# A change to a kernel

A Trainium2 kernel in raw Bass. Each change is traced through the code before it is run; then its result is given, and at the end why.

## The inputs

From the reference program:

~~~python
kernel_name = 'mk_macaron_d2_jaxref_r8_c2bab6'
~~~

The reference program's inputs, by name, type and shape:

~~~text
L0_attn_x: float32 [4, 1024, 128]
L0_attn_qkv_w: float32 [384, 128]
L0_attn_qkv_b: float32 [384]
L0_attn_proj_w: float32 [128, 128]
L0_attn_proj_b: float32 [128]
L0_ffn_W_r: float32 [128, 128]
L0_ffn_W_k: float32 [128, 128]
L0_ffn_W_v: float32 [128, 128]
L0_ffn_mu_r: float32 [128]
L0_ffn_mu_k: float32 [128]
L1_attn_Wq: float32 [128, 128]
L1_attn_bq: float32 [128]
L1_attn_Wk: float32 [128, 128]
L1_attn_bk: float32 [128]
L1_attn_Wv: float32 [128, 128]
L1_attn_bv: float32 [128]
L1_attn_Wo: float32 [128, 128]
L1_attn_bo: float32 [128]
L1_ffn_norm_scale: float32 [128]
L1_ffn_w_router: float32 [8, 128]
L1_ffn_w_up: float32 [8, 512, 128]
L1_ffn_w_down: float32 [8, 128, 256]
~~~

## The kernel

This version passes the check below. Parts that the changes do not touch are left out, as marked.

~~~python
from contextlib import ExitStack
from itertools import chain
import numpy as np
import concourse.bass as bass
from concourse import mybir
F32 = mybir.dt.float32
BF16 = mybir.dt.bfloat16
I32 = mybir.dt.int32
U32 = mybir.dt.uint32
ALU = mybir.AluOpType
ACT_FN = mybir.ActivationFunctionType
AX_X = mybir.AxisListType.X
P = 128
BATCH, SEQ, DIM = 4, 1024, 128
TOKENS = BATCH * SEQ
TILES = TOKENS // P
TPB = SEQ // P
BANK = 512
TPG = BANK // P
GROUPS = TILES // TPG
HEADS, HD = 16, 8
EXPERTS, TOPK, HIDDEN = 8, 2, 256
LN_EPS, RMS_EPS = 1e-5, 1e-6
SLOT_TILES = TOKENS * TOPK // P + EXPERTS - 1
SLOTS = SLOT_TILES * P
EXPERT_COLS = 2 * HIDDEN + HIDDEN // P * DIM
Q_PARTS = (0, 0, 1, 1, 0, 2)
K_PARTS = (0, 1, 0, 1, 2, 0)
QK_ROWS = len(Q_PARTS) * HD
MAX_ROWS = 2
MAX_SCORE = 60.0
STACK = 64
PAIRS = HEADS // 2
HEADS_PER_GROUP = 4
class Step:
    def __init__(self, issue):
        self.issue, self.raises = issue, []
    def then_inc(self, sem, by):
        self.raises.append((sem, by))
class Queue:
    def __init__(self):
        self.steps, self.registers = [], {}
    def put(self, issue):
        self.steps.append(Step(issue))
        return self.steps[-1]
    def issue_all(self, engine):
        for step in self.steps:
            instruction = step.issue(engine)
            for sem, by in step.raises:
                instruction.then_inc(sem, by)
    def only_if(self, flag, body):
        def issue(engine):
            with engine.If(engine.value_load(flag, min_val=0, max_val=1) != 0):
                body.issue_all(engine)
        self.put(issue)
    def wait_ge(self, *a):
        return self.put(lambda e: e.wait_ge(*a))
    def dma_start(self, *a, **k):
        return self.put(lambda e: e.dma_start(*a, **k))
    def indirect_dma_start(self, *a, **k):
        return self.put(lambda e: e.indirect_dma_start(*a, **k))
    def matmul(self, *a, **k):
        return self.put(lambda e: e.matmul(*a, **k))
    def load_offset(self, key, offset):
        def issue(e):
            self.registers[key] = e.value_load(offset, min_val=0, max_val=(EXPERTS - 1) * EXPERT_COLS)
        self.put(issue)
    def matmul_by_expert(self, out, stationary, moving, width, key, start=True, stop=True):
        return self.put(lambda e: e.matmul(out, stationary, moving[:, bass.ds(self.registers[key], width)],
                                           start=start, stop=stop))
    def transpose(self, *a, **k):
        return self.put(lambda e: e.transpose(*a, **k))
    def activation(self, *a, **k):
        return self.put(lambda e: e.activation(*a, **k))
    def memset(self, *a, **k):
        return self.put(lambda e: e.memset(*a, **k))
    def tensor_copy(self, *a, **k):
        return self.put(lambda e: e.tensor_copy(*a, **k))
    def tensor_scalar(self, *a, **k):
        return self.put(lambda e: e.tensor_scalar(*a, **k))
    def tensor_tensor(self, *a, **k):
        return self.put(lambda e: e.tensor_tensor(*a, **k))
    def scalar_tensor_tensor(self, *a, **k):
        return self.put(lambda e: e.scalar_tensor_tensor(*a, **k))
    def tensor_tensor_scan(self, *a, **k):
        return self.put(lambda e: e.tensor_tensor_scan(*a, **k))
    def tensor_reduce(self, *a, **k):
        return self.put(lambda e: e.tensor_reduce(*a, **k))
    def reciprocal(self, *a, **k):
        return self.put(lambda e: e.reciprocal(*a, **k))
    def bn_stats(self, *a, **k):
        return self.put(lambda e: e.bn_stats(*a, **k))
    def bn_aggr(self, *a, **k):
        return self.put(lambda e: e.bn_aggr(*a, **k))
class Program:
    def __init__(self, nc):
        self.sbuf_tensor, self.psum_tensor = nc.sbuf_tensor, nc.psum_tensor
        self.semaphore, self.dram_tensor = nc.semaphore, nc.dram_tensor
        self.tensor, self.vector, self.scalar, self.gpsimd, self.sync = (Queue() for _ in range(5))
    def build(self, nc):
        with nc.Block() as block:
            block.tensor(self.tensor.issue_all)
            block.vector(self.vector.issue_all)
            block.scalar(self.scalar.issue_all)
            block.gpsimd(self.gpsimd.issue_all)
            block.sync(self.sync.issue_all)
class Signal:
    def __init__(self, nc, ctx, name):
        self.sem, self.count, self.name = ctx.enter_context(nc.semaphore(name)), 0, name
    def after(self, instruction, by=1):
        instruction.then_inc(self.sem, by)
        self.count += by
        return (self, self.count)
def wait(engine, *marks):
    for mark in marks:
        if mark is not None:
            engine.wait_ge(mark[0].sem, mark[1])
class Ring:
    def __init__(self, banks):
        self.banks, self.free, self.n = list(banks), [None] * len(banks), -1
    def take(self):
        self.n = (self.n + 1) % len(self.banks)
        return self.n, self.banks[self.n], self.free[self.n]
    def narrow(self, engine, other, banks):
        wait(engine, *self.free)
        wait(other, *self.free)
        self.banks, self.free, self.n = list(banks), [None] * len(banks), -1
class Stage:
    def __init__(self, core, name):
        self.core, self.nc, self.name, self.ctx = core, core.nc, name, ExitStack()
        ctx = core.ctx
        self.pe = Signal(self.nc, ctx, f"{name}_pe")
        self.dve = Signal(self.nc, ctx, f"{name}_dve")
        self.act = Signal(self.nc, ctx, f"{name}_act")
        self.pool = Signal(self.nc, ctx, f"{name}_pool")
        self.dmas = []
    def sbuf(self, name, shape, dtype=F32):
        return self.ctx.enter_context(self.nc.sbuf_tensor(f"{self.name}_{name}", shape, dtype))
    def dma_signal(self, name):
        s = Signal(self.nc, self.core.ctx, f"{self.name}_{name}")
        self.dmas.append(s)
        return s
    def close(self):
        for engine in self.core.engines:
            for s in (self.pe, self.dve, self.act, self.pool, *self.dmas):
                if s.count:
                    wait(engine, (s, s.count))
        self.ctx.close()
PRODUCT, LONG_PRODUCT, OTHER = "uses the tensor engine", "fills the time of two such pieces", "uses others only"
class Side:
    def __init__(self):
        self.work = []
        self.rest = 0
    def add(self, work, first=False):
        one = [work, next(work)]
        self.work.insert(0 if first else len(self.work), one)
        return one
    def piece(self, one):
        try:
            one[1] = next(one[0])
        except StopIteration:
            self.work.remove(one)
    def run(self):
        products = 0
        for one in self.work[:2]:
            kind = one[1]
            if kind != OTHER:
                products += 1
                if self.rest or products > 1:
                    continue
            self.piece(one)
            if kind == LONG_PRODUCT:
                self.rest = 2
        self.rest = max(0, self.rest - 1)
    def finish(self, one):
        while one in self.work:
            self.piece(one)
    def finish_all(self):
        while self.work:
            self.finish(self.work[0])
class Core:
    def __init__(self, nc, ctx):
        self.nc, self.ctx = nc, ctx
        self.engines = (nc.tensor, nc.vector, nc.scalar, nc.gpsimd, nc.sync)
    def sbuf(self, name, shape, dtype=F32):
        return self.ctx.enter_context(self.nc.sbuf_tensor(name, shape, dtype))
def take_statistics(core, st, group, ready):
    wait(core.nc.vector, ready)
    for t in range(group * TPG, (group + 1) * TPG):
        m = st.dve.after(core.nc.vector.bn_stats(out=core.stats[:, t, :], in_=core.x[:, t, :]))
    wait(core.nc.vector, m)
    for t in range(group * TPG, (group + 1) * TPG):
        st.dve.after(core.nc.vector.bn_aggr(out=core.moments[:, t, :], in_=core.stats[:, t, :]))
def norm_factors(core, st, with_rms=False):
    nc = core.nc
    V = nc.vector
    var, std, fix = (st.sbuf(f"ln_{k}", [P, TILES]) for k in ("var", "std", "fix"))
    st.rstd = st.sbuf("rstd", [P, TILES])
    def chained(instruction):
        m = st.dve.after(instruction)
        wait(V, m)
        return m
    def inverse_root(m, out):
        wait(nc.scalar, m)
        m = st.act.after(nc.scalar.activation(std[:, :], var[:, :], ACT_FN.Sqrt))
        wait(V, m)
        chained(V.reciprocal(out, std[:, :]))
        chained(V.tensor_tensor(fix[:, :], var[:, :], out, ALU.mult))
        chained(V.tensor_tensor(fix[:, :], fix[:, :], out, ALU.mult))
        chained(V.tensor_scalar(fix[:, :], fix[:, :], -0.5, 1.5, ALU.mult, ALU.add))
        return chained(V.tensor_tensor(out, out, fix[:, :], ALU.mult))
# ... lines 212 to 214 left out
        st.scale_rms = st.sbuf("rms_scale", [P, TILES])
# ... lines 216 to 220 left out
def normalised(core, st, group, out, factors_ready, free=None):
    V = core.nc.vector
    wait(V, factors_ready, free)
    for i in range(TPG):
        t = group * TPG + i
        m = st.dve.after(V.tensor_scalar(out[:, i, :], core.x[:, t, :], core.moments[:, t, 0:1], st.rstd[:, t:t + 1],
                                         ALU.subtract, ALU.mult))
    return m
def to_channels(core, st, ring, source, ready, out, engine):
    nc = core.nc
    slot, bank, free = ring.take()
    wait(nc.tensor, free, ready)
    for i in range(TPG):
        m = nc.tensor.transpose(core.ps[:, bank, i * P:(i + 1) * P], source[:, i, :], core.ident[:, :])
# ... lines 235 to 242 left out
def channel_mix(core, name, w, mu_r, mu_k):
    nc = core.nc
    T, V, A, G = nc.tensor, nc.vector, nc.scalar, nc.gpsimd
    st = Stage(core, name)
    ring = Ring(range(8))
    m_factors = norm_factors(core, st)
    xt = st.sbuf("xt", [P, BATCH, 1 + SEQ])
    m_zero = st.pool.after(G.memset(xt[:, :, 0:1], 0.0))
    rest = st.sbuf("rest", [P, 2])
# ... lines 252 to 259 left out
    NB = 2
# ... lines 261 to 265 left out
        slot, bank, free = ring.take()
# ... lines 267 to 279 left out
    def normalise(g):
        if g < GROUPS:
            m_xn[g] = normalised(core, st, g, xn[:, g % NB, :, :], m_factors, m_xn_read.get(g - NB))
    def turn(g):
        if g < GROUPS:
            b, at = g // 2, (g % 2) * BANK
            m_xn_read[g], m_xt[g] = to_channels(core, st, ring, xn[:, g % NB, :, :], m_xn[g],
                                                xt[:, b, 1 + at:1 + at + BANK], "act")
# ... lines 288 to 290 left out
    for g in range(GROUPS):
        b, at = g // 2, (g % 2) * BANK
        turn(g + 1)
        slot, bank, free = ring.take()
# ... lines 295 to 301 left out
        slot, bank, free = ring.take()
        wait(T, free)
        for i in range(TPG):
            o = core.ps[:, bank, i * P:(i + 1) * P]
            T.matmul(o, xt[:, b, 1 + at + i * P:1 + at + (i + 1) * P], mixed[:, 0, :], start=True, stop=False)
            m = T.matmul(o, xt[:, b, at + i * P:at + (i + 1) * P], mixed[:, 1, :], start=False, stop=True)
        m = st.pe.after(m)
        wait(A, m, m_value_free.get(g - NB))
# ... lines 310 to 319 left out
def project_group(core, st, ring, heads_out, ready, group, weights, bias_rows, scratch, scratch_free):
    nc = core.nc
    T, V = nc.tensor, nc.vector
    slot, bank, free = ring.take()
# ... lines 324 to 328 left out
    m = ring.free[slot] = st.dve.after(V.tensor_copy(scratch, core.ps[:, bank, :]))
    yield PRODUCT
    slot, bank, free = ring.take()
    wait(T, free, m)
    for i in range(TPG):
        m = T.matmul(core.ps[:, bank, i * P:(i + 1) * P], scratch[:, i * P:(i + 1) * P], weights, start=True, stop=True)
    m_scratch = m = st.pe.after(m)
    xg = core.x[:, group * TPG:(group + 1) * TPG, :]
# ... lines 337 to 340 left out
    m_added = st.pool.after(nc.gpsimd.tensor_tensor(xg, xg, bias_rows[:, None, :].broadcast_to([P, TPG, DIM]), ALU.add))
    return m_read, m_scratch, m_added
def load_stacks(core, signal, parts, qk, stack):
    for s in range(2):
        for row, part in enumerate(K_PARTS if qk else Q_PARTS):
            src = parts[qk, part].rearrange("(r s d) t -> s d r t", s=2, d=HD)[s]
            rows = slice(s * STACK + row * HD, s * STACK + (row + 1) * HD)
            m = signal.after(core.nc.sync.dma_start(stack[rows, s, :, :] if qk else stack[rows, :, :], src), 16)
    return m
def softmax_attention(core, w, dram):
    nc = core.nc
    T, V, A, G, S = nc.tensor, nc.vector, nc.scalar, nc.gpsimd, nc.sync
    st = Stage(core, "attn")
    VW = HD + 1
    HALVES = SEQ // BANK
    LAG, NP = 2, 3
    HEAD_GROUPS = HEADS // HEADS_PER_GROUP
    SCORE_BANKS, PV_BANK, AUX_BANKS = ((0, 1), (2, 3), (4, 5)), 6, (7,)
    qs = st.sbuf("q_stack", [P, 2, PAIRS, SEQ], BF16)
    ks = st.sbuf("k_stack", [P, 2, 2, PAIRS, SEQ], BF16)
    v = st.sbuf("v", [P, 2, TPB, HEADS, VW])
    probs = st.sbuf("probs", [P, NP, HEADS_PER_GROUP * BANK])
    xn = st.sbuf("xn", [P, TPG, DIM])
    xt = st.sbuf("xt", [P, SEQ])
    t_cos, t_sin = (st.sbuf(k, [P, BANK]) for k in ("t_cos", "t_sin"))
    roped, square = (st.sbuf(k, [P, 2, BANK]) for k in ("roped", "square"))
    parts = st.sbuf("parts", [P, 2, 3, BANK], BF16)
    k_norms = st.sbuf("k_norms", [P, HALVES])
    k_top, k_of = st.sbuf("k_top", [P, 1]), st.sbuf("k_of", [P, HEADS])
    q_norm = st.sbuf("q_norm", [P, TPB, HEADS])
    upper, lower, width, neg_max = (st.sbuf(k, [P, HEADS, TPB]) for k in ("upper", "lower", "width", "neg_max"))
    lowest = st.sbuf("lowest", [P, 1])
    wide = st.sbuf("wide", [P, BATCH], I32)
    half_max = st.sbuf("half_max", [P, HEADS, TPB, HALVES])
    max_parts = st.sbuf("max_parts", [P, 2, P], BF16)
# ... lines 376 to 383 left out
    m_factors = norm_factors(core, st)
    wait(V, core.m_rope)
    def blank_stacks(buffer):
        ones = float(np.frombuffer(np.array([0x3F80, 0x3F80], np.uint16).tobytes(), np.float32)[0])
        def fill(rows, stacks, value):
            m = st.pool.after(G.memset(stacks[rows].rearrange("p r t -> p (r t)").bitcast(F32), value))
            wait(G, m)
            return m
        fill(slice(0, P), qs[:, buffer, :, :], 0.0)
        for s in range(2):
            fill(slice((1 - s) * STACK, (2 - s) * STACK), ks[:, buffer, s, :, :], 0.0)
            m = fill(slice(s * STACK + 32, (s + 1) * STACK), ks[:, buffer, s, :, :], ones)
        return m
    m_blank = {0: blank_stacks(0)}
    ring = Ring(range(8))
    own_head = core.own_block[:, :].rearrange("p (h c) -> p h c", c=HD + 1)[:, :, 0]
    m_stack_free, m_v_free = [None, None], [None, None]
    m_stack, m_v, m_max, m_xt = {}, {}, {}, {}
    m_xn_read, m_xt_read, m_squared, m_parts_stored = {}, None, [None, None], [None, None]
    m_norms = None
    def rows_in(b):
        for half in range(HALVES):
            g = HALVES * b + half
            m = normalised(core, st, g, xn[:, :, :], m_factors, m_xn_read.get(g - 1))
            yield PRODUCT
            wait(V, m_xt_read)
            m_xn_read[g], m_xt[b, half] = to_channels(core, st, ring, xn[:, :, :], m,
                                                      xt[:, half * BANK:(half + 1) * BANK], "dve")
    def project(b):
        turns = [(qk, half) for qk in range(2) for half in range(HALVES)]
        m_rotated, m_square = {}, {}
        def rotate(i):
            nonlocal m_xt_read
            qk, half = turns[i]
            cols = slice(half * BANK, (half + 1) * BANK)
            for which in range(2):
                yield LONG_PRODUCT
                slot, bank, free = ring.take()
                wait(T, free, m_xt[b, half])
                m = m_xt_read = st.pe.after(T.matmul(core.ps[:, bank, :], w["qk"][:, 2 * qk + which, :], xt[:, cols],
                                                     start=True, stop=True))
                wait(V, m, m_rotated.get(i - 1))
                table, dst = ((core.cos, t_cos), (core.sin, t_sin))[which]
                m = ring.free[slot] = st.dve.after(V.scalar_tensor_tensor(
                    dst[:, :], core.ps[:, bank, :], w["qk_bias"][:, 2 * qk + which:2 * qk + which + 1],
                    table[:, cols], ALU.add, ALU.mult))
            wait(G, m)
            m_rotated[i] = st.pool.after(G.tensor_tensor(roped[:, i % 2, :], t_cos[:, :], t_sin[:, :], ALU.add))
        def split(i):
            qk, half = turns[i]
            cols = slice(half * BANK, (half + 1) * BANK)
            k = i % 2
            wait(V, m_rotated[i], m_squared[k])
            m = m_square[i] = st.dve.after(V.tensor_tensor(square[:, k, :], roped[:, k, :], roped[:, k, :], ALU.mult))
            wait(V, m, m_parts_stored[k])
            for part in range(3):
                m = st.dve.after(V.tensor_copy(parts[:, k, part, :], roped[:, k, :]))
                wait(V, m)
                if part < 2:
                    m = st.dve.after(V.tensor_tensor(roped[:, k, :], roped[:, k, :], parts[:, k, part, :], ALU.subtract))
                    wait(V, m)
            wait(S, m, m_stack.get(b - 2))
            m_parts_stored[k] = parts_dma[k].after(
                S.dma_start(dram["parts"][b % 2, qk, :, :, cols].rearrange("k p t -> p k t"), parts[:, k, :, :]), 16)
        def norms(i):
            nonlocal m_norms
            qk, half = turns[i]
            k = i % 2
            slot, bank, free = ring.take()
            wait(T, free, m_square[i])
            if qk:
                m = m_squared[k] = st.pe.after(T.matmul(core.ps[:, bank, :], core.same_head[:, :], square[:, k, :],
                                                        start=True, stop=True))
                wait(V, m, m_norms)
                m_norms = ring.free[slot] = st.dve.after(V.tensor_reduce(k_norms[:, half:half + 1],
                                                                        core.ps[:, bank, :], AX_X, ALU.max))
                return
            for j in range(TPG):
                m = T.matmul(core.ps[:, bank, j * HEADS:(j + 1) * HEADS], square[:, k, j * P:(j + 1) * P], own_head,
                             start=True, stop=True)
            m = m_squared[k] = st.pe.after(m)
            wait(V, m)
            m_norms = ring.free[slot] = st.dve.after(V.tensor_copy(
                q_norm[:, half * TPG:(half + 1) * TPG, :].rearrange("p t h -> p (t h)"),
                core.ps[:, bank, 0:TPG * HEADS]))
        yield from rotate(0)
        for i in range(len(turns)):
            if i + 1 < len(turns):
                yield from rotate(i + 1)
            yield OTHER
            split(i)
            yield LONG_PRODUCT if turns[i][0] else PRODUCT
            norms(i)
            if i % HALVES == HALVES - 1:
                fill_stacks(b, turns[i][0])
    def values(b):
        nonlocal m_xt_read
        wait(V, m_v_one)
        for half in range(HALVES):
            yield LONG_PRODUCT
            slot, bank, free = ring.take()
            wait(T, free, m_xt[b, half])
            for i in range(TPG):
                at = half * BANK + i * P
                m = T.matmul(core.ps[:, bank, i * P:(i + 1) * P], xt[:, at:at + P], w["v"], start=True, stop=True)
            m_xt_read = m = st.pe.after(m)
            wait(V, m, m_v_free[b % 2])
            m_v[b] = ring.free[slot] = st.dve.after(V.tensor_tensor(
                v[:, b % 2, half * TPG:(half + 1) * TPG, :, 0:HD],
                core.ps[:, bank, :].rearrange("p (t h d) -> p t h d", t=TPG, h=HEADS),
                w["v_bias"].rearrange("p (h d) -> p h d", h=HEADS)[:, None, :, :].broadcast_to([P, TPG, HEADS, HD]),
                ALU.add))
    def fill_stacks(b, qk):
        wait(S, *m_parts_stored, m_stack_free[b % 2], m_blank[b % 2])
        m_stack[b] = load_stacks(core, stack_dma[b % 2], dram["parts"][b % 2], qk,
                                 (ks[:, b % 2, :, :, :] if qk else qs[:, b % 2, :, :]))
    def true_maxima(b):
        pe, dve = Signal(nc, core.ctx, f"max_pe{b}"), Signal(nc, core.ctx, f"max_dve{b}")
        products, reductions = Queue(), Queue()
        turns = [(pair, qt, s, half) for pair in range(PAIRS) for qt in range(TPB) for s in range(2)
                 for half in range(HALVES)]
        m_reduced = {}
        for i, (pair, qt, s, half) in enumerate(turns):
            rows = slice(s * STACK, s * STACK + QK_ROWS)
            bank = AUX_BANKS[i % len(AUX_BANKS)]
            wait(products, m_reduced.get(i - len(AUX_BANKS)))
            m = pe.after(products.matmul(core.ps[:, bank, :], qs[rows, b % 2, pair, qt * P:(qt + 1) * P],
                                         ks[rows, b % 2, s, pair, half * BANK:(half + 1) * BANK], start=True, stop=True))
            wait(reductions, m)
            m_reduced[i] = dve.after(reductions.tensor_reduce(half_max[:, 2 * pair + s, qt, half:half + 1],
                                                              core.ps[:, bank, :], AX_X, ALU.max))
        wait(reductions, m_reduced[len(turns) - 1])
        m = dve.after(reductions.tensor_reduce(
            neg_max[:, :, :].rearrange("p h q -> p (h q)"), half_max[:, :, :, :].rearrange("p h q k -> p (h q) k"),
            AX_X, ALU.max, negate=True))
        wait(products, m)
        return products, reductions
    def chained(instruction):
        m = st.dve.after(instruction)
        wait(V, m)
        return m
    def shifts(b):
        SAMPLE = BANK // (HEADS_PER_GROUP * TPB)
        yield PRODUCT
        wait(V, m_norms)
        chained(V.tensor_reduce(k_top[:, :], k_norms[:, :], AX_X, ALU.max))
        m = chained(V.tensor_scalar(k_of[:, :], own_head, k_top[:, 0:1], 1.0 / HD, ALU.mult, ALU.mult))
        slot, bank, free = ring.take()
        wait(T, free, m)
        m = st.pe.after(T.matmul(core.ps[:, bank, 0:HEADS], core.ones_f[:, :], k_of[:, :], start=True, stop=True))
        wait(V, m)
        ring.free[slot] = chained(V.tensor_tensor(
# ... lines 536 to 538 left out
        for s, first in ((s, first) for s in range(2) for first in range(0, PAIRS, HEADS_PER_GROUP)):
            yield PRODUCT
            slot, bank, free = ring.take()
            wait(T, free, m_stack[b])
# ... lines 543 to 561 left out
        slot, bank, free = ring.take()
# ... lines 563 to 567 left out
        products, reductions = true_maxima(b)
# ... lines 569 to 571 left out
        slot, bank, free = ring.take()
        m = st.pe.after(T.transpose(core.ps[:, bank, 0:P], neg_max[:, :, :].rearrange("p h q -> p (h q)"),
                                    core.ident[:, :]))
        wait(V, m, (max_store, max_store.count) if max_store.count else None)
        chained(V.tensor_copy(max_parts[:, 0, :], core.ps[:, bank, 0:P]))
        m = ring.free[slot] = st.dve.after(V.tensor_tensor(max_parts[:, 1, :], core.ps[:, bank, 0:P],
# ... lines 578 to 581 left out
        for s in range(2):
            first = s * STACK + QK_ROWS
            src = dram["maxima"][b].rearrange("k (r s j) q -> s k r (j q)", s=2, j=TPB)[s]
            m_max[b] = max_load.after(S.dma_start(qs[first:first + MAX_ROWS, b % 2, :, :], src), 16)
    def prepare(b, pause):
        yield from rows_in(b)
        yield from project(b)
        yield from values(b)
        for _ in range(pause):
            yield OTHER
        yield from shifts(b)
# ... lines 593 to 596 left out
    def scores_and_exp(n, b, group, half, kt):
        if kt == group == half == 0:
            wait(T, m_max[b])
        for e in range(2):
            k = (2 * n + e) % len(SCORE_BANKS)
            pair = 2 * group + e
            wait(T, slot_free[k])
            for s in range(2):
                m = T.matmul(core.ps[:, SCORE_BANKS[k][s], :], ks[:, b % 2, s, pair, kt * P:(kt + 1) * P],
                             qs[:, b % 2, pair, half * BANK:(half + 1) * BANK], start=True, stop=True)
            m = m_stack_free[b % 2] = st.pe.after(m)
            wait(A, m, m_pv.get(n - NP) if e == 0 else None)
            slot_free[k] = st.act.after(A.activation(
                probs[:, n % NP, 2 * e * BANK:2 * (e + 1) * BANK],
                core.ps[:, SCORE_BANKS[k][0]:SCORE_BANKS[k][1] + 1, :].rearrange("p a n -> p (a n)"), ACT_FN.Exp,
                scale=HD ** -0.5))
        m_exp[n] = slot_free[k]
    def weighted_sums(n, b, group, half, kt):
        wait(T, m_exp[n], *((m_v[b], pv_free[0]) if kt == 0 else ()))
        for j in range(HEADS_PER_GROUP):
            m = T.matmul(core.ps[32 * j:32 * j + VW, PV_BANK, :], v[:, b % 2, kt, HEADS_PER_GROUP * group + j, :],
                         probs[:, n % NP, j * BANK:(j + 1) * BANK], start=kt == 0, stop=kt == TPB - 1)
        m_pv[n] = m_v_free[b % 2] = st.pe.after(m)
        if kt == TPB - 1:
            side.add(divide(m_pv[n], b, group, half), first=True)
    def divide(m, b, group, half):
        k = (HALVES * group + half) % 2
        wait(V, m, m_sums_read[k])
        m = pv_free[0] = st.dve.after(V.tensor_copy(sums[:, k, :], core.ps[:, PV_BANK, :]))
        yield PRODUCT
        slot, bank, free = ring.take()
        wait(T, m, free)
# ... lines 629 to 633 left out
        m = st.dve.after(V.reciprocal(inv[:, k, :, :], got[:, :, :, HD]))
        wait(V, m, m_heads_read[half] if group == 0 else None)
        out = heads_out[:, half, :, group * 32:(group + 1) * 32].rearrange("p t (j d) -> p t j d", d=HD)
        m = ring.free[slot] = st.dve.after(V.tensor_tensor(
            out, got[:, :, :, 0:HD], inv[:, k, :, :, None].broadcast_to([P, TPG, HEADS_PER_GROUP, HD]), ALU.mult))
        if group == HEAD_GROUPS - 1:
            yield PRODUCT
            g = HALVES * b + half
            m_heads_read[half], m_scratch[0], m = yield from project_group(
                core, st, ring, heads_out[:, half, :, :], m, g, w["proj"], w["proj_bias"], scratch[:, :], m_scratch[0])
            yield OTHER
            yield OTHER
            take_statistics(core, st, g, m)
    for _ in prepare(0, 0):
        pass
    ring.narrow(T, V, AUX_BANKS)
    m_pv_zero = st.dve.after(V.memset(core.ps[:, PV_BANK, :], 0.0))
    wait(T, m_pv_zero)
    m_blank[1] = blank_stacks(1)
    side, ahead = Side(), None
    steps = [(b, group, half, kt) for b in range(BATCH) for group in range(HEAD_GROUPS) for half in range(HALVES)
             for kt in range(TPB)]
    for n in range(len(steps) + LAG):
        if n < len(steps):
            if steps[n][1:] == (0, 0, 0):
                side.finish(ahead)
                b = steps[n][0]
                ahead = side.add(prepare(b + 1, 10)) if b + 1 < BATCH else None
            scores_and_exp(n, *steps[n])
        if n >= LAG:
            weighted_sums(n - LAG, *steps[n - LAG])
        side.run()
    side.finish_all()
    st.close()
def experts(core, name, w, dram):
    nc = core.nc
    T, V, A, G, S = nc.tensor, nc.vector, nc.scalar, nc.gpsimd, nc.sync
    st = Stage(core, name)
    SCORE = 7
    ring = Ring(range(SCORE))
    m_factors = norm_factors(core, st, with_rms=True)
    xl, xr = st.sbuf("xl", [P, TILES, DIM]), st.sbuf("xr", [P, TILES, DIM])
    token_dma = st.dma_signal("token_store")
    rows = dram["tokens"].rearrange("(t p) c -> p t c", p=P)
    NX = 3
    xrt = st.sbuf("xrt", [P, NX, BANK])
    m_xl, m_xrt, m_score = {}, {}, {}
    def router(g):
        wait(T, m_xrt[g])
        for i in range(TPG):
            at = (g * TPG + i) * EXPERTS
            m = T.matmul(core.ps[:, SCORE, at:at + EXPERTS], xrt[:, g % NX, i * P:(i + 1) * P], w["router"],
                         start=True, stop=True)
        m_score[g] = st.pe.after(m)
    def normalise(g):
        if g < GROUPS:
            m_xl[g] = normalised(core, st, g, xl[:, g * TPG:(g + 1) * TPG, :], m_factors)
    normalise(0)
    normalise(1)
    for g in range(GROUPS):
        tiles = slice(g * TPG, (g + 1) * TPG)
        normalise(g + 2)
        wait(A, m_xl[g])
# ... lines 697 to 708 left out
    def wide(k, dtype=F32):
        return st.sbuf(k, N8, dtype)
    def bc(narrow):
        return narrow[:, :, None].broadcast_to(N8)
    def v_(instruction):
        m = st.dve.after(instruction)
        wait(V, m)
        return m
    score, key, scored2 = wide("score"), wide("key"), wide("scored2")
# ... lines 718 to 736 left out
    both = wide("both", BF16)
# ... lines 738 to 796 left out
    CHUNK = 16
# ... lines 798 to 803 left out
    CR, CT = [P, CHUNK, P], [P, CHUNK, SLOT_TILES]
    for k in range(TILES * TOPK // CHUNK):
# ... lines 806 to 815 left out
        m_weight = st.pool.after(G.tensor_tensor(tile_value[:, k % 2, :, 1, :], tile_hot[:, k % 2, :, :],
                                                 weight_c[:, :, None].broadcast_to(CT), ALU.mult))
        wait(T, m_row, m_weight, free_l if k == 0 else None)
        for i in range(CHUNK):
            n = k * CHUNK + i
# ... lines 821 to 839 left out
    NG, NB = 6, 3
# ... lines 841 to 847 left out
    XT, UP, HT, DOWN = (0, 1), (2, 3), (4, 5), (6, 7)
# ... lines 849 to 852 left out
    def gather(j):
        wait(G, m_xt.get(j - NG))
        m_g[j] = gather_dma[j % NG].after(G.indirect_dma_start(
            out=gathered[:, j % NG, :], out_offset=None, in_=dram["tokens"],
            in_offset=bass.IndirectOffsetOnAxis(ap=src_i[:, j:j + 1], axis=0)), 16)
    def turn(j):
        wait(T, m_g[j], m_gt.get(j - 2))
        m_xt[j] = st.pe.after(T.transpose(core.ps[:, XT[j % 2], 0:P], gathered[:, j % NG, :], core.ident[:, :]))
        wait(V, m_xt[j], m_up.get(j - NB))
        m_gt[j] = st.dve.after(V.tensor_copy(gt[:, j % NB, :], core.ps[:, XT[j % 2], 0:P]))
    def up(j):
        wait(T, m_gt[j], m_h.get(j - 2), m_silu.get(j - 2))
        bank = UP[j % 2]
        m_up[j] = st.pe.after(T.matmul_by_expert(core.ps[:, bank, :], gt[:, j % NB, :], w["all"], 2 * HIDDEN, j))
        wait(A, m_up[j], m_h.get(j - NB))
        m_silu[j] = st.act.after(A.activation(silu[:, j % NB, :], core.ps[:, bank, HIDDEN:2 * HIDDEN], ACT_FN.Silu))
        wait(V, m_silu[j], m_htp.get(j - NB))
        m_h[j] = st.dve.after(V.tensor_tensor(h[:, j % NB, :], core.ps[:, bank, 0:HIDDEN], silu[:, j % NB, :], ALU.mult))
    def turn_hidden(j):
        wait(T, m_h[j], m_ht.get(j - 2))
        bank = HT[j % 2]
        for k in range(2):
            m = T.transpose(core.ps[:, bank, k * P:(k + 1) * P], h[:, j % NB, k * P:(k + 1) * P], core.ident[:, :])
        m_htp[j] = st.pe.after(m)
        wait(A, m_htp[j], m_down.get(j - NB))
        m_ht[j] = st.act.after(A.activation(ht[:, j % NB, :], core.ps[:, bank, 0:HIDDEN], ACT_FN.Copy))
    def down(j):
        wait(T, m_ht[j], m_y.get(j - 2))
        bank = DOWN[j % 2]
        for k in range(2):
            m = T.matmul_by_expert(core.ps[:, bank, 0:DIM], ht[:, j % NB, k * P:(k + 1) * P],
                                   w["all"][:, 2 * HIDDEN + k * DIM:], DIM, j, start=k == 0, stop=k == 1)
        m_down[j] = st.pe.after(m)
        free = (scatter_dma[j % NG], scatter_dma[j % NG].count) if j >= NG else None
        wait(A, m_down[j], free)
        m_y[j] = st.act.after(A.activation(y[:, j % NG, :], core.ps[:, bank, 0:DIM], ACT_FN.Copy,
                                           scale=listed[:, 1, j:j + 1]))
    def scatter(j):
        wait(G, m_y[j])
        scatter_dma[j % NG].after(G.indirect_dma_start(
            out=dram["routed"], out_offset=bass.IndirectOffsetOnAxis(ap=dst_i[:, j:j + 1], axis=0),
            in_=y[:, j % NG, :], in_offset=None), 16)
    AHEAD = 4
# ... lines 896 to 920 left out
    NK = 4
# ... lines 922 to 936 left out
def linear_attention(core, w, dram):
    nc = core.nc
    T, V, A, G, S = nc.tensor, nc.vector, nc.scalar, nc.gpsimd, nc.sync
    st = Stage(core, "lin")
    VW, PAD = HD + 1, P // HEADS_PER_GROUP
    HEAD_GROUPS = HEADS // HEADS_PER_GROUP
    SCORE_BANKS, OUT_BANKS, AUX_BANKS = (0, 1, 2, 3), (4, 5), (6, 7)
    NQ, NS = 3, 5
# ... lines 945 to 950 left out
    xn, xt = st.sbuf("xn", [P, 2, TPG, DIM]), st.sbuf("xt", [P, 2, BANK])
    z, e, ln, rest = (st.sbuf(n, [P, 2, BANK]) for n in ("z", "e", "ln", "rest"))
    parts = st.sbuf("parts", [P, 2, 3, BANK], BF16)
    scores = st.sbuf("scores", [P, NS, BANK])
    state, update = st.sbuf("state", [P, 2, HEADS, VW]), st.sbuf("update", [P, 2, HEADS, VW])
# ... lines 956 to 962 left out
    def blank_stacks(n):
        G.memset(ks[:, n, :, :, :].rearrange("p s r t -> p (s r t)").bitcast(F32), 0.0)
        return st.pool.after(G.memset(qs[:, n, :, :].rearrange("p r t -> p (r t)").bitcast(F32), 0.0))
    m_blank = {0: blank_stacks(0)}
    for bank in OUT_BANKS:
# ... lines 968 to 977 left out
    m_xn_read, m_xt_read, m_rest_read, m_k_read, m_parts = {}, {}, {}, {}, {}
# ... lines 979 to 981 left out
    m_group_end = {}
    def prepare(g):
        n = g % NQ
        m = normalised(core, st, g, xn[:, g % 2, :, :], m_factors, m_xn_read.get(g - 2))
        yield PRODUCT
        wait(A, m_xt_read.get(g - 2))
        m_xn_read[g], m_xt = to_channels(core, st, ring, xn[:, g % 2, :, :], m, xt[:, g % 2, :], "act")
        yield PRODUCT
# ... lines 990 to 1003 left out
        slot, bank, free = ring.take()
# ... lines 1005 to 1008 left out
        m_xt_read[g] = m = st.pe.after(m)
# ... lines 1010 to 1015 left out
        engine, done = (G, V), (st.pool, st.dve)
# ... lines 1017 to 1026 left out
        for i in (1, 0):
            wait(engine[i], *m_rest[i])
            m = done[i].after(engine[i].tensor_tensor(rest[:, i, :], ln[:, i, :], rest[:, i, :], ALU.add))
            wait(V, m, m_group_end.get(g - NQ) if i == 0 else m_k_read.get(g - 2))
            m_value[i] = m_rest_read[g, i] = st.dve.after(V.scalar_tensor_tensor(
                dst[i], z[:, i, :], 0.0, rest[:, i, :], ALU.max, ALU.add))
            yield OTHER
        m_q[g] = m_value[0]
        def rounded(i, part):
            if part == 0:
                wait(A, (parts_dma[i], parts_dma[i].count) if parts_dma[i].count else None)
            wait(A, m_value[i])
            m_part[i] = st.act.after(A.activation(parts[:, i, part, :], rest[:, i, :] if part else dst[i], ACT_FN.Copy))
        def less(i, part):
            wait(engine[i], m_part[i], m_rest_read[g, i])
            m_value[i] = done[i].after(engine[i].tensor_tensor(
                rest[:, i, :], rest[:, i, :] if part else dst[i], parts[:, i, part, :], ALU.subtract))
        def stored(i):
            m_parts_made[g, i] = m_part[i]
            wait(S, m_part[i], m_stack.get(g - NQ))
            m_parts[g, i] = parts_dma[i].after(S.dma_start(dram["lin_parts"][n, i].rearrange("k p t -> p k t"),
                                                           parts[:, i, :, :]), 16)
# ... lines 1049 to 1053 left out
        slot, bank, free = ring.take()
# ... lines 1055 to 1076 left out
    def fill_stacks(g):
        wait(S, m_parts[g, 0], m_parts[g, 1], m_group_scored.get(g - NQ), m_blank[g % NQ])
        n = g % NQ
        for qk, stack in ((0, qs[:, n, :, :]), (1, ks[:, n, :, :, :])):
            m_stack[g] = load_stacks(core, stack_dma[n], dram["lin_parts"][n], qk, stack)
    m_masked, m_av, m_inter, m_state = {}, {}, {}, {}
    score_free, out_free = [None] * len(SCORE_BANKS), [None] * 2
    def own_scores(n, g, c, gr):
        bank = SCORE_BANKS[n % len(SCORE_BANKS)]
        wait(T, score_free[n % len(SCORE_BANKS)], m_stack[g] if c == gr == 0 else None)
        by_act = n % 2
        tokens = slice(c * P, (c + 1) * P)
# ... lines 1089 to 1097 left out
        engine = A if by_act else V
        wait(engine, m, m_av.get(n - NS))
        if by_act:
            m = st.act.after(A.activation(scores[:, n % NS, :], core.ps[:, bank, :], ACT_FN.Relu))
# ... lines 1102 to 1107 left out
    def weighted_sums(n, g, c, gr):
        u = g * TPG + c
        out = core.ps[:, OUT_BANKS[u % 2], gr * P:(gr + 1) * P]
        first = u % TPB == 0
        wait(T, out_free[u % 2] if gr == 0 else None, None if first else m_state[u], m_q[g])
        if not first:
            for j in range(HEADS_PER_GROUP):
                m = T.matmul(out[PAD * j:PAD * j + VW, :], state[:, u % 2, gr * HEADS_PER_GROUP + j, :],
                             q[:, g % NQ, c * P:(c + 1) * P], start=True, stop=False)
            m_inter[u] = st.pe.after(m)
        wait(T, m_masked[n], m_v[g])
        for j in range(HEADS_PER_GROUP):
            m = T.matmul(out[PAD * j:PAD * j + VW, :], v[:, g % NQ, c, gr * HEADS_PER_GROUP + j, :],
                         scores[:, n % NS, j * P:(j + 1) * P], start=first, stop=True)
        m_av[n] = m_group_end[g] = st.pe.after(m)
# ... lines 1123 to 1126 left out
        slot, bank, free = ring.take()
# ... lines 1128 to 1141 left out
    def finish(u, n):
        g, c = divmod(u, TPG)
        wait(V, m_av[n], m_sums_read.get(u - 2))
        m = out_free[u % 2] = st.dve.after(V.tensor_copy(sums[:, u % 2, :], core.ps[:, OUT_BANKS[u % 2], :]))
        yield PRODUCT
        slot, bank, free = ring.take()
        wait(T, m, free)
        for i in range(HEAD_GROUPS):
            mm = T.transpose(core.ps[:, bank, i * P:(i + 1) * P], sums[:, u % 2, i * P:(i + 1) * P], core.ident[:, :])
        m = m_sums_read[u] = st.pe.after(mm)
        got = core.ps[:, bank, :].rearrange("p (h c) -> p h c", c=PAD)
        wait(V, m)
        m = st.dve.after(V.reciprocal(inv[:, u % 2, :], got[:, :, HD]))
        wait(V, m, m_heads_read.get(g - 2))
        m = ring.free[slot] = st.dve.after(V.tensor_tensor(
            heads_out[:, g % 2, c, :].rearrange("p (h d) -> p h d", h=HEADS), got[:, :, 0:HD],
            inv[:, u % 2, :, None].broadcast_to([P, HEADS, HD]), ALU.mult))
        if c == TPG - 1:
            yield PRODUCT
            marks = yield from project_group(core, st, ring, heads_out[:, g % 2, :, :], m, g, w["qkvo"][:, 3, :],
                                             w["o_bias"], scratch[:, :], m_scratch[0])
            m_heads_read[g], m_scratch[0], m_added[g] = marks
            yield OTHER
            yield OTHER
            take_statistics(core, st, g, m_added[g])
# ... lines 1167 to 1176 left out
    LAG, START = 3, 1
    side, ahead = Side(), None
# ... lines 1179 to 1195 left out
def macaron_kernel(bass_nc, t, stages=6, first=0):
    nc = Program(bass_nc)
    with ExitStack() as ctx:
        core = Core(nc, ctx)
        S, V, G = nc.sync, nc.vector, nc.gpsimd
        core.x = core.sbuf("x", [P, TILES, DIM])
        core.ps = ctx.enter_context(nc.psum_tensor("ps", [P, 8, BANK], F32))
        load = Stage(core, "load")
        done = load.dma_signal("in")
        def loaded(name, shape, dtype=F32):
            buf = core.sbuf("c_" + name, shape, dtype)
            done.after(nc.scalar.dma_start(buf[:], t[name]), 16)
            return buf
# ... lines 1209 to 1213 left out
        core.ident = loaded("ident", [P, P])
        mix_w = loaded("mix_w", [P, 3, DIM])
        mus = loaded("mus", [P, 2])
        core.causal = loaded("causal", [P, P])
        core.own_block = loaded("own_block", [P, HEADS * (HD + 1)])
        core.head_in_4 = loaded("head_in_4", [P, HEADS_PER_GROUP])
        core.slot_tile = loaded("slot_tile", [P, SLOT_TILES])
        core.spare_row = loaded("spare_row", [P, SLOT_TILES])
        core.iota_p = loaded("iota_p", [P, P])
        core.lane1 = loaded("lane1", [P, 1])
        core.same_head = loaded("same_head", [P, P])
        core.rev_expert = loaded("rev_expert", [P, EXPERTS])
        core.number1 = loaded("number1", [P, TILES * TOPK])
# ... lines 1227 to 1236 left out
        core.before = core.sbuf("before_bf", [P, P], BF16)
        core.ones_bf = core.sbuf("ones_bf", [P, P], BF16)
        core.ones_f = core.sbuf("ones_f", [P, P])
        load.pool.after(G.memset(core.ones_f[:, :], 1.0))
        core.stats = core.sbuf("stats", [P, TILES, 6])
        core.moments = core.sbuf("moments", [P, TILES, 2])
        core.zeros = core.sbuf("zeros", [P, TILES * EXPERTS])
# ... lines 1244 to 1251 left out
        dram = {
            "parts": nc.dram_tensor("qk_parts", [2, 2, 3, P, SEQ], BF16, kind="Internal").ap(),
            "lin_parts": nc.dram_tensor("lin_qk_parts", [3, 2, 3, P, BANK], BF16, kind="Internal").ap(),
            "maxima": nc.dram_tensor("row_maxima", [BATCH, 2, P, P], BF16, kind="Internal").ap(),
            "tokens": nc.dram_tensor("tokens", [TOKENS, DIM], F32, kind="Internal").ap(),
            "routed": nc.dram_tensor("routed", [TOKENS * TOPK + SLOTS, DIM], F32, kind="Internal").ap(),
        }
        mix = [mix_w[:, i, :] for i in range(3)]
        with ExitStack() as rope_ctx:
            core.cos = rope_ctx.enter_context(nc.sbuf_tensor("cos", [P, SEQ], F32))
            core.sin = rope_ctx.enter_context(nc.sbuf_tensor("sin", [P, SEQ], F32))
# ... lines 1263 to 1273 left out
        with ExitStack() as late:
            expert_w = late.enter_context(nc.sbuf_tensor("expert_w", [P, EXPERTS, EXPERT_COLS], F32))
# ... lines 1276 to 1296 left out
def constants():
# ... lines 1298 to 1307 left out
    return {
        "cos": np.tile(cos.T, (HEADS, 1)).astype(f), "sin": np.tile((sin * sign).T, (HEADS, 1)).astype(f),
# ... lines 1310 to 1314 left out
        "slot_tile": np.tile(ar(SLOT_TILES, dtype=f), (P, 1)), "spare_row": spare.astype(f),
        "iota_p": np.tile(ar(P, dtype=f), (P, 1)), "lane1": ar(1, P + 1, dtype=f)[:, None],
        "number1": (ar(TILES * TOPK)[None, :] * P + ar(P)[:, None] + 1).astype(f),
        "same_head": (head[:, None] == head[None, :]).astype(f),
        "rev_expert": np.tile(ar(EXPERTS, 0, -1, dtype=f), (P, 1)),
    }
def layout(i):
# ... lines 1322 to 1324 left out
    a = {k: np.asarray(v) for k, v in i.items()}
    def cols(*ws):
        return c(np.stack([w.T for w in ws], axis=1))
    def rows(*bs):
        return c(np.broadcast_to(np.stack(bs)[None], (P, len(bs), DIM)))
# ... lines 1330 to 1344 left out
def kernel(**inputs):
    import concourse.bacc as _bacc
    from concourse.bass_utils import run_bass_kernel_spmd as _run
    nc = _bacc.Bacc("TRN2", target_bir_lowering=False, num_devices=1)
    arrays = {**layout(inputs), **constants()}
    t = {n: nc.dram_tensor("in_" + n, a.shape, mybir.dt.from_np(a.dtype), kind="ExternalInput").ap()
         for n, a in arrays.items()}
    t["out"] = nc.dram_tensor("out_0", (TOKENS, DIM), F32, kind="ExternalOutput").ap()
    macaron_kernel(nc, t)
    r = _run(nc, [{"in_" + n: a for n, a in arrays.items()}], core_ids=[0])
    return r.results[0]["out_0"].reshape(BATCH, SEQ, DIM)
~~~

## The check

Each version is built for the chip and then run in the instruction-level simulator with its race detector on. The run must end, and the outputs must be finite and agree with the reference within bounds. A version can fail by a data race, a semaphore race, a deadlock, NaN or inf, wrong values, a read of memory that it has not written, or a refusal by the build. The simulator fills memory that was never written with NaN and refuses most reads of bytes that still belong to an earlier tile.

## Change 1, to the kernel above

~~~diff
--- before.py
+++ after.py
@@ -353,6 +353,7 @@
     st = Stage(core, "attn")
     VW = HD + 1
     HALVES = SEQ // BANK
+    PAUSE = 3
     LAG, NP = 2, 3
     HEAD_GROUPS = HEADS // HEADS_PER_GROUP
     SCORE_BANKS, PV_BANK, AUX_BANKS = ((0, 1), (2, 3), (4, 5)), 6, (7,)
@@ -396,6 +397,7 @@
         return m
     m_blank = {0: blank_stacks(0)}
     ring = Ring(range(8))
+    PIECES = (slice(0, BANK // 2), slice(BANK // 2, BANK))
     own_head = core.own_block[:, :].rearrange("p (h c) -> p h c", c=HD + 1)[:, :, 0]
     m_stack_free, m_v_free = [None, None], [None, None]
     m_stack, m_v, m_max, m_xt = {}, {}, {}, {}
@@ -417,11 +419,14 @@
             qk, half = turns[i]
             cols = slice(half * BANK, (half + 1) * BANK)
             for which in range(2):
-                yield LONG_PRODUCT
+                yield PRODUCT
                 slot, bank, free = ring.take()
                 wait(T, free, m_xt[b, half])
-                m = m_xt_read = st.pe.after(T.matmul(core.ps[:, bank, :], w["qk"][:, 2 * qk + which, :], xt[:, cols],
-                                                     start=True, stop=True))
+                for piece in PIECES:
+                    if piece.start:
+                        yield PRODUCT
+                    m = m_xt_read = st.pe.after(T.matmul(core.ps[:, bank, piece], w["qk"][:, 2 * qk + which, :],
+                                                         xt[:, cols][:, piece], start=True, stop=True))
                 wait(V, m, m_rotated.get(i - 1))
                 table, dst = ((core.cos, t_cos), (core.sin, t_sin))[which]
                 m = ring.free[slot] = st.dve.after(V.scalar_tensor_tensor(
@@ -449,11 +454,15 @@
             nonlocal m_norms
             qk, half = turns[i]
             k = i % 2
+            yield PRODUCT
             slot, bank, free = ring.take()
             wait(T, free, m_square[i])
             if qk:
-                m = m_squared[k] = st.pe.after(T.matmul(core.ps[:, bank, :], core.same_head[:, :], square[:, k, :],
-                                                        start=True, stop=True))
+                for piece in PIECES:
+                    if piece.start:
+                        yield PRODUCT
+                    m = m_squared[k] = st.pe.after(T.matmul(core.ps[:, bank, piece], core.same_head[:, :],
+                                                            square[:, k, piece], start=True, stop=True))
                 wait(V, m, m_norms)
                 m_norms = ring.free[slot] = st.dve.after(V.tensor_reduce(k_norms[:, half:half + 1],
                                                                         core.ps[:, bank, :], AX_X, ALU.max))
@@ -472,18 +481,19 @@
                 yield from rotate(i + 1)
             yield OTHER
             split(i)
-            yield LONG_PRODUCT if turns[i][0] else PRODUCT
-            norms(i)
+            yield from norms(i)
             if i % HALVES == HALVES - 1:
                 fill_stacks(b, turns[i][0])
     def values(b):
         nonlocal m_xt_read
         wait(V, m_v_one)
         for half in range(HALVES):
-            yield LONG_PRODUCT
+            yield PRODUCT
             slot, bank, free = ring.take()
             wait(T, free, m_xt[b, half])
             for i in range(TPG):
+                if i == TPG // 2:
+                    yield PRODUCT
                 at = half * BANK + i * P
                 m = T.matmul(core.ps[:, bank, i * P:(i + 1) * P], xt[:, at:at + P], w["v"], start=True, stop=True)
             m_xt_read = m = st.pe.after(m)
@@ -658,7 +668,7 @@
             if steps[n][1:] == (0, 0, 0):
                 side.finish(ahead)
                 b = steps[n][0]
-                ahead = side.add(prepare(b + 1, 10)) if b + 1 < BATCH else None
+                ahead = side.add(prepare(b + 1, PAUSE)) if b + 1 < BATCH else None
             scores_and_exp(n, *steps[n])
         if n >= LAG:
             weighted_sums(n - LAG, *steps[n - LAG])
~~~

### Trace

1. Hunks in order.
 - Constants: `PAUSE = 3`, and `PIECES`, two column slices 0:256 and 256:512.
 - `rotate`: the kind becomes PRODUCT. The single 512-wide matmul becomes two 256-wide matmuls into one ring bank, with `yield PRODUCT` between them. Touches `core.ps[:, bank]`, `xt`, `st.pe`, `ring.free[slot]`.
 - `norms`: becomes a generator with a yield at its head. The `same_head` product is cut in two with a yield between. Touches `square`, a ring bank, `m_squared`, `k_norms`.
 - `project`: `yield from norms(i)` replaces the yield and the call.
 - `values`: yields PRODUCT, with another yield before i == 2, in the middle of four matmuls into one ring bank.
 - Main loop: the pause goes from 10 to 3.

2. Operand legality. A matmul output `core.ps[:, bank, piece]` is 256 fp32 = 1024 bytes inside one 2 KiB bank. The moving operand `xt[:, cols][:, piece]` is 256 columns of the same 512. With half = 1 and piece 1 this is xt columns 768:1024, inside SEQ = 1024. `square[:, k, piece]` is likewise inside its 512. These are legal, and no SBUF is added.

3. Does `start=True` on the second half damage the first? The Trainium skill's PSUM page says that it clears the written bits of the whole bank but not the data. Each half is a complete product with `stop=True`, and nothing accumulates onto the first half afterwards. The clearing alone does no harm.

4. Does the consumer wait for both pieces? `m` is rebound on each trip, so `wait(V, m, ...)` takes the second mark. The TensorE page says that matmuls complete in program order, so the first piece is finished too. The same holds for `m_squared[k]` and `m_xt_read`. With no other user of the bank, `scalar_tensor_tensor` would read a full result.

5. `norms` as a generator: the bare `return` in the qk branch ends it, `nonlocal m_norms` still stands, and `yield from` runs it before `fill_stacks`. `split(i)` still precedes the matmul, which waits on `m_square[i]`. A later `split` waits on `m_squared[k]`, set before that split is reached. This closes.

6. The shorter pause. `shifts` begins fewer steps after `values`, but its first score use has `wait(T, free, m_stack[b])`, and `wait(V, m_norms)` guards the norms. Parts of `shifts` are left out; the printed waits do not depend on the pause.

7. Now the ring. `take()` returns `self.free[self.n]` and reserves nothing; a slot is protected only once `ring.free[slot]` has been assigned. After `ring.narrow(T, V, AUX_BANKS)` with `AUX_BANKS = (7,)`, every take returns slot 0, bank 7. The old code had no yield between `take()` and the assignment in these functions; the new code has one. Question: can another generator take bank 7 during that yield?

8. `prepare(0, 0)` is drained alone by `for _ in prepare(0, 0): pass` before the narrowing. It cannot interleave with anything and is clean.

9. Main loop by hand for `prepare(1, 3)`, which is added at n = 0. `add` runs it to the first yield in `rows_in`. The `side.run()` calls then go:
 - n=0: `to_channels` half 0, normalise half 1, yield.
 - n=1: `to_channels` half 1, then `rotate(0)` which=0 yields.
 - n=2: take, piece 0, inner yield.
 - n=3: piece 1 and the DVE read; the which=1 yield.
 - n=4: take, piece 0, inner yield.
 - n=5: piece 1, DVE read, Pool add; `rotate(1)` which=0 yields.
 - n=6: take, piece 0, inner yield.
 - n=7: piece 1, DVE read sets `ring.free[0]`; the which=1 yield.
 - n=8: take, piece 0 into bank 7 columns 0:256, inner yield.

10. At n=9, LAG = 2, so `weighted_sums(7, ...)` has kt = 7 = TPB - 1. It executes `side.add(divide(...), first=True)`. The `next` inside `add` issues the copy of PV bank 6 to `sums` and stops at PRODUCT. Then `side.run()` sees work[0] = divide and work[1] = prepare, both PRODUCT. Divide runs; for prepare `products > 1` holds, so it is skipped while half way through its bank.

11. Divide now calls `ring.take()`: slot 0, bank 7, with `free` the DVE mark from n=7. Its transposes are in the lines left out, but the printed part shows a take, `wait(T, m, free)`, and then `got[:, :, :, HD]` and `got[:, :, :, 0:HD]` read by VectorE, the last read being assigned to `ring.free[slot]`. So `got` lies in the taken bank. Its shape, TPG by 4 heads in the 32-column layout of the four PV row blocks, fits the full 512 columns. Group is 0 here, so divide then ends.

12. At n=10 prepare resumes at piece 1: `T.matmul(core.ps[:, 7, 256:512], ...)`. Its `wait(T, free, ...)` was issued before the yield, at n=8, with the old mark. Is the tensor queue held behind divide's VectorE reads by anything else? `scores_and_exp(10)` waits on `slot_free`, which are ScalarE marks, and those activations wait on PE marks only. `weighted_sums(8)` has kt = 0 and waits on `m_exp[8]`, the old `m_v[0]` and `pv_free[0]`. The last is divide's first copy, issued before the reciprocal and multiply. None of these covers the `reciprocal` or `tensor_tensor` that read bank 7.

13. Hence TensorE writes bank 7, columns 256:512, while VectorE may still read `got` in tokens 2 and 3 of the same columns. Nothing orders these accesses. The PSUM page also makes a TensorE write beside a VectorE read in one bank and quadrant a collision, disjoint columns included.

14. Value damage follows as well. Piece 0, in columns 0:256, was overwritten by divide's output, so the later `scalar_tensor_tensor` takes attention sums in place of projections for half its columns. That is finite and wrong, but shows only in the output comparison.

15. The remaining places, `values` and the qk branch of `norms`, hold the bank across a yield in the same way. Divides are added at n = 9, 17, 25, 33 and so on, so they may hit these too. No wait cycle appears: every mark waited on is issued earlier. Deadlock closes.

16. Weighing: the issue order of steps 9 to 12 is fixed by the generator code. The unordered PE write against the DVE read of bank 7 comes first, at n=10. Wrong values come behind it. The forecast is a data race on PSUM bank 7.

Verdict before the run: it fails with a data race (chance of passing: 3 in 100).

### Result

The version failed with a data race.

~~~text
PsumBankConflict: PSUM bank conflict (core 0): DVE READ(ps) and the earlier PE WRITE(ps) both use PSUM bank 7, partitions 0-31, and nothing orders them: the earlier instruction is PE instruction #419 and engine DVE is only synchronized with PE instructions through #410.
Prior Instruction I-1159 :  PE Matmult out=[dt.float32@ps_set+3840:[[4096, 128], [1, 256]]] in=[dt.float32@attn_xt_set+768:[[1024, 128], [1, 256]], dt.float32@c_qk_w_set+128:[[512, 128], [1, 128]]] start_tensor_calc=True stop_tensor_calc=True tile_size=(128, 128) tile_position=(0, 0)  update:S[attn_pe]++1
Current Instruction I-16469 : DVE Reciprocal wait:S[attn_pe]>=71 out=[dt.float32@attn_inv_set:[[32, 128], [1, 16]]] in=[dt.float32@ps_set+3592:[[4096, 128], [32, 16]]]  update:S[attn_dve]++1
~~~

## Trying a fix

Steps 9 to 13 found this: PE #419, writing bank 7 columns 256:512 from `w["qk"]` row 1 and xt 768:1024, is the resumed piece; the Reciprocal reading ps+3592 is divide's, synchronized only through #410. No bank may stay held across a yield in `rotate`, `norms` or `values`.

~~~diff
--- before.py
+++ after.py
@@ -367,5 +367,5 @@
     roped, square = (st.sbuf(k, [P, 2, BANK]) for k in ("roped", "square"))
     parts = st.sbuf("parts", [P, 2, 3, BANK], BF16)
-    k_norms = st.sbuf("k_norms", [P, HALVES])
+    k_norms = st.sbuf("k_norms", [P, 2 * HALVES])
     k_top, k_of = st.sbuf("k_top", [P, 1]), st.sbuf("k_of", [P, HEADS])
     q_norm = st.sbuf("q_norm", [P, TPB, HEADS])
@@ -420,17 +420,15 @@
             cols = slice(half * BANK, (half + 1) * BANK)
             for which in range(2):
-                yield PRODUCT
-                slot, bank, free = ring.take()
-                wait(T, free, m_xt[b, half])
+                table, dst = ((core.cos, t_cos), (core.sin, t_sin))[which]
                 for piece in PIECES:
-                    if piece.start:
-                        yield PRODUCT
+                    yield PRODUCT
+                    slot, bank, free = ring.take()
+                    wait(T, free, m_xt[b, half])
                     m = m_xt_read = st.pe.after(T.matmul(core.ps[:, bank, piece], w["qk"][:, 2 * qk + which, :],
                                                          xt[:, cols][:, piece], start=True, stop=True))
-                wait(V, m, m_rotated.get(i - 1))
-                table, dst = ((core.cos, t_cos), (core.sin, t_sin))[which]
-                m = ring.free[slot] = st.dve.after(V.scalar_tensor_tensor(
-                    dst[:, :], core.ps[:, bank, :], w["qk_bias"][:, 2 * qk + which:2 * qk + which + 1],
-                    table[:, cols], ALU.add, ALU.mult))
+                    wait(V, m, m_rotated.get(i - 1))
+                    m = ring.free[slot] = st.dve.after(V.scalar_tensor_tensor(
+                        dst[:, piece], core.ps[:, bank, piece], w["qk_bias"][:, 2 * qk + which:2 * qk + which + 1],
+                        table[:, cols][:, piece], ALU.add, ALU.mult))
             wait(G, m)
             m_rotated[i] = st.pool.after(G.tensor_tensor(roped[:, i % 2, :], t_cos[:, :], t_sin[:, :], ALU.add))
@@ -455,17 +453,19 @@
             qk, half = turns[i]
             k = i % 2
+            if qk:
+                for which, piece in enumerate(PIECES):
+                    yield PRODUCT
+                    slot, bank, free = ring.take()
+                    wait(T, free, m_square[i])
+                    m = m_squared[k] = st.pe.after(T.matmul(core.ps[:, bank, piece], core.same_head[:, :],
+                                                            square[:, k, piece], start=True, stop=True))
+                    wait(V, m, m_norms)
+                    at = 2 * half + which
+                    m_norms = ring.free[slot] = st.dve.after(V.tensor_reduce(k_norms[:, at:at + 1],
+                                                                            core.ps[:, bank, piece], AX_X, ALU.max))
+                return
             yield PRODUCT
             slot, bank, free = ring.take()
             wait(T, free, m_square[i])
-            if qk:
-                for piece in PIECES:
-                    if piece.start:
-                        yield PRODUCT
-                    m = m_squared[k] = st.pe.after(T.matmul(core.ps[:, bank, piece], core.same_head[:, :],
-                                                            square[:, k, piece], start=True, stop=True))
-                wait(V, m, m_norms)
-                m_norms = ring.free[slot] = st.dve.after(V.tensor_reduce(k_norms[:, half:half + 1],
-                                                                        core.ps[:, bank, :], AX_X, ALU.max))
-                return
             for j in range(TPG):
                 m = T.matmul(core.ps[:, bank, j * HEADS:(j + 1) * HEADS], square[:, k, j * P:(j + 1) * P], own_head,
@@ -489,19 +489,20 @@
         wait(V, m_v_one)
         for half in range(HALVES):
-            yield PRODUCT
-            slot, bank, free = ring.take()
-            wait(T, free, m_xt[b, half])
-            for i in range(TPG):
-                if i == TPG // 2:
-                    yield PRODUCT
-                at = half * BANK + i * P
-                m = T.matmul(core.ps[:, bank, i * P:(i + 1) * P], xt[:, at:at + P], w["v"], start=True, stop=True)
-            m_xt_read = m = st.pe.after(m)
-            wait(V, m, m_v_free[b % 2])
-            m_v[b] = ring.free[slot] = st.dve.after(V.tensor_tensor(
-                v[:, b % 2, half * TPG:(half + 1) * TPG, :, 0:HD],
-                core.ps[:, bank, :].rearrange("p (t h d) -> p t h d", t=TPG, h=HEADS),
-                w["v_bias"].rearrange("p (h d) -> p h d", h=HEADS)[:, None, :, :].broadcast_to([P, TPG, HEADS, HD]),
-                ALU.add))
+            for first in range(0, TPG, TPG // 2):
+                yield PRODUCT
+                slot, bank, free = ring.take()
+                wait(T, free, m_xt[b, half])
+                last = first + TPG // 2
+                for i in range(first, last):
+                    at = half * BANK + i * P
+                    m = T.matmul(core.ps[:, bank, i * P:(i + 1) * P], xt[:, at:at + P], w["v"], start=True, stop=True)
+                m_xt_read = m = st.pe.after(m)
+                wait(V, m, m_v_free[b % 2])
+                m_v[b] = ring.free[slot] = st.dve.after(V.tensor_tensor(
+                    v[:, b % 2, half * TPG + first:half * TPG + last, :, 0:HD],
+                    core.ps[:, bank, first * P:last * P].rearrange("p (t h d) -> p t h d", t=TPG // 2, h=HEADS),
+                    w["v_bias"].rearrange("p (h d) -> p h d", h=HEADS)[:, None, :, :].broadcast_to(
+                        [P, TPG // 2, HEADS, HD]),
+                    ALU.add))
     def fill_stacks(b, qk):
         wait(S, *m_parts_stored, m_stack_free[b % 2], m_blank[b % 2])
~~~

Each piece now takes the bank, is read by VectorE and sets `ring.free[slot]` before the next yield, so divide always receives a current mark and cannot overwrite a pending half. The yields between halves and `PAUSE = 3` stay. `k_norms` grows by 8 bytes per partition, and its reduction then covers four maxima. The left-out parts of `shifts` under the shorter pause remain the chief risk, a small one since waits guard the printed uses. Chance of passing: 90 in 100.

The patched version passed the check.

The run confirms that the patch cures the fault: every piece's VectorE read and `ring.free[slot]` now come before the next yield. It was not run on a chip, and no hunk was tested alone. Given up: once the ring is narrowed to bank 7, the second half's product also waits for the first half's read. "No bank may stay held across a yield" is too absolute: keeping every other `take()` out until the mark would serve too.

## Why change 1 failed

The deciding rule is that two engines' accesses to the same quadrant of one PSUM bank need an order between them. The Trainium skill's PSUM page makes a TensorE write and a VectorE read in one bank and quadrant a hardware collision when they overlap in time, with wrong reads. On a chip the Reciprocal could also read the resumed product in place of `divide`'s sums, since half of its reads fall in columns 256:512, which PE #419 writes. Whatever the timing, `divide`'s transposes likely overwrite piece 0 in queue order (not run). Before the change the bank was safe because no yield fell between the `take()` and the mark.

The trace in hindsight. The verdict was right. Steps 9 to 12 decided it, and they hold.

Step 11 inferred the bank of `got` from the printed take, wait, reads and `ring.free[slot]`, because the lines that define it were left out; the message settles it with offset 3592 and `[32, 16]`. Step 6 rested in part on left-out lines of `shifts`; the patched version keeps `PAUSE = 3` and passes.

The overwritten piece 0 of step 14 and the further places of step 15 were not shown by a run of their own. The patched version has neither hazard, since `rotate`, `norms` and `values` now yield only before a `take()` or after its mark is recorded.

To carry over. When a yield is added to a cooperative generator, check whether it falls between taking a PSUM bank and recording the mark that frees it. If so, run the scheduler by hand to see whether another generator can take the same bank there.
